# A change to a kernel

A Trainium2 kernel in raw Bass. Each change is traced through the code before it is run; then its result is given, and at the end why.

## The inputs

The reference program's inputs, by name, type and shape:

~~~text
L0_attn_x: float32 [1, 2048, 128]
L0_attn_w_down_q: float32 [64, 128]
L0_attn_w_down_kv: float32 [64, 128]
L0_attn_w_up_q: float32 [1024, 64]
L0_attn_w_up_k: float32 [1024, 64]
L0_attn_w_up_v: float32 [1024, 64]
L0_attn_w_out: float32 [128, 1024]
L0_attn_ln_scale: float32 [128]
L0_attn_ln_bias: float32 [128]
L0_ffn_Wg: float32 [16, 128]
L0_ffn_W1: float32 [16, 128, 128]
L0_ffn_b1: float32 [16, 128]
L0_ffn_W2: float32 [16, 128, 128]
L0_ffn_b2: float32 [16, 128]
L0_ffn_W3: float32 [16, 128, 128]
L0_ffn_b3: float32 [16, 128]
L1_attn_W_dkv: float32 [128, 32]
L1_attn_W_uk: float32 [32, 512]
L1_attn_W_uv: float32 [32, 512]
L1_attn_W_dq: float32 [128, 64]
L1_attn_W_uq: float32 [64, 512]
L1_attn_W_qr: float32 [64, 256]
L1_attn_W_kr: float32 [128, 32]
L1_attn_W_out: float32 [512, 128]
L1_attn_idx_wq: float32 [128, 256]
L1_attn_idx_wk: float32 [128, 64]
L1_attn_idx_w: float32 [4]
L1_attn_raw_delta: float32 [16]
L1_ffn_t_emb: float32 [4, 128]
L1_ffn_sw1: float32 [128, 256]
L1_ffn_sb1: float32 [256]
L1_ffn_sw3: float32 [128, 256]
L1_ffn_sb3: float32 [256]
L1_ffn_sw2: float32 [256, 128]
L1_ffn_sb2: float32 [128]
L1_ffn_w1: float32 [8, 128, 128]
L1_ffn_b1: float32 [8, 128]
L1_ffn_w2: float32 [8, 128, 128]
L1_ffn_b2: float32 [8, 128]
~~~

## The kernel

This version passes the check below. Parts that the changes do not touch are left out, as marked.

~~~python
import math
from contextlib import ExitStack
import numpy as np
import concourse.bass as bass
from concourse import mybir
F32 = mybir.dt.float32
F16 = mybir.dt.float16
BF16 = mybir.dt.bfloat16
U16 = mybir.dt.uint16
U32 = mybir.dt.uint32
ALU = mybir.AluOpType
ACT = mybir.ActivationFunctionType
AX = mybir.AxisListType
P = 128
T = 2048
NT = T // P
D = 128
CH = 512
NCH = T // CH
LN_EPS = 1e-5
H0 = 16
DH0 = 64
# ... lines 23 to 27 left out
ROUTE_SCALE = 2.5
H1 = 8
DH1 = 64
CKV = 32
CQ = 64
ROPE1 = 32
HALF1 = ROPE1 // 2
NIDX = 4
KTS = 96
LW = 64
FAR = KTS - LW
SCALE1 = float((DH1 + ROPE1) ** -0.5)
E1 = 8
HS = 256
HR = 128
class Order:
    def __init__(self, eng, sem):
        self.eng, self.sem, self.n = eng, sem, 0
    def mark(self, ins):
        ins.then_inc(self.sem, 1)
        self.n += 1
    def wait(self):
        self.eng.wait_ge(self.sem, self.n)
    def link(self, ins):
        self.mark(ins)
        self.wait()
def inverse_root(dve, own, work, var_ready, std_ready, k):
    stats, mv, var, std, rec, t, rstd = work
    dve.wait_ge(std_ready, k + 1)
    own.link(dve.reciprocal(rec[:], std[:]))
    own.link(dve.tensor_tensor(t[:], rec[:], rec[:], ALU.mult))
    own.link(dve.tensor_tensor(t[:], t[:], var[:], ALU.mult))
    own.link(dve.tensor_scalar(t[:], t[:], -0.5, 1.5, ALU.mult, ALU.add))
    own.link(dve.tensor_tensor(rstd[:], rec[:], t[:], ALU.mult))
def layer_norm(dve, own, src, dst, work, var_ready, std_ready, k, normed=None):
# ... lines 63 to 72 left out
        ins = dve.tensor_scalar(dst[:, i, :], src[:, i, :], mv[:, i, 0:1], rstd[:, i:i + 1], ALU.subtract, ALU.mult)
# ... lines 74 to 79 left out
def norm_work(sb, tag):
    return (sb(f"stats{tag}", [P, NT, 6], F32), sb(f"mv{tag}", [P, NT, 2], F32),
            *(sb(f"{n}{tag}", [P, NT], F32) for n in ("var", "std", "rec", "newton", "rstd")))
def allocators(nc, ctx):
    return (lambda n, s, d: ctx.enter_context(nc.sbuf_tensor(n, s, d)),
            lambda n, s, d: ctx.enter_context(nc.psum_tensor(n, s, d)),
            lambda n: ctx.enter_context(nc.semaphore(n)))
def latents(nc, dram, x, ident, keep):
    with ExitStack() as ctx:
        sb, ps, sem = allocators(nc, ctx)
# ... lines 90 to 97 left out
        work = norm_work(sb, "0")
# ... lines 99 to 122 left out
            def _(act):
                def high_half(i):
                    w = keep[weights[i]]
                    act.wait_ge(w_in[i % 2], 16 * (i // 2 + 1))
                    act.activation(w[:], stage[i % 2][:, 0:w.shape[1]], ACT.Copy).then_inc(w_high, 1)
                high_half(0)
                high_half(1)
                for k in range(2):
                    act.wait_ge(var0, k + 1)
                    act.activation(work[3][:], work[2][:], ACT.Sqrt).then_inc(std0, 1)
                for i in range(2, len(weights)):
                    high_half(i)
# ... lines 135 to 164 left out
            def _(pool):
                for i, w in enumerate(weights):
                    cols = slice(0, keep[w].shape[1])
                    pool.wait_ge(w_high, i + 1)
                    pool.tensor_tensor(keep[w][LAT0:P, :], stage[i % 2][LAT0:P, cols], keep[w][LAT0:P, :],
                                       ALU.subtract).then_inc(w_split, 1)
                pool.wait_ge(xh_ready, 1)
                pool.wait_ge(w_split, len(weights))
                pool.tensor_tensor(x[:], x[:], xa[:], ALU.add)
# ... lines 174 to 191 left out
KPAIR = KT0 // 2
STEPS = NCH * KPAIR
ALL = H0 * STEPS
QT = CH // P
VW = 2 * DH0 + 1
LAG = 4
SLOTS = 5
WIDE = 3
SCORES = 3
AUX = 3
ROPED = 4
QRING = 4
def rope_at(kind, h, c):
    g = NCH * h + c
    if kind == "k":
        return max(STEPS * (h - 1) - 5 + KPAIR * c, 1) if h else -24 + c
    return max(KPAIR * g - 17, -9 if g == 1 else 0) if g else -25
def aux_units():
    plan = []
    for h in range(H0):
        for c in range(NCH):
            g, end = NCH * h + c, KPAIR * (NCH * h + c + 1) + LAG
            for kind in "kq":
                plan += [(rope_at(kind, h, c), "rope", (kind, h, c, part)) for part in range(2)]
            plan += [(KPAIR * g - 12.5 + n / 2, "max", (g, n)) for n in range(NCH * QT)]
            plan += [(KPAIR * g - 3.5, "shift", g), (end, "norm", g)]
            plan += [(end + 1.5, "turn", g), (end + 3, "out", g)] if h % 2 else []
        plan += [(STEPS * h - 15 + 2 * i, "v", (h, i)) for i in range(2)]
    return sorted(plan, key=lambda w: w[0])
def in_step(plan, st):
    if st < 0:
        return [w[1:] for w in plan if w[0] < 0]
    if st == ALL:
        return [w[1:] for w in plan if w[0] >= ALL]
    return [w[1:] for w in plan if st <= w[0] < st + 1]
def heads(nc, dram, x, keep):
    with ExitStack() as ctx:
        sb, ps, sem = allocators(nc, ctx)
# ... lines 230 to 258 left out
        def chunk(kind, h, c):
            return (ka[h % 2], kb[h % 2], slice(c * CH, (c + 1) * CH)) if kind == "k" else (
                qa[(NCH * h + c) % QRING], qb[(NCH * h + c) % QRING], slice(0, CH))
        with nc.Block() as block:
            @block.gpsimd
            def _(pool):
                def rope_low(r):
                    kind, h, c = ropes[r]
                    a, b, cols = chunk(kind, h, c)
                    dst = a if kind == "k" else b
                    pool.wait_ge(hi_ready, r + 1)
                    pool.tensor_tensor(dst[0:LAT0, cols], roped[r % ROPED][0:LAT0, :], a[0:LAT0, cols], ALU.subtract
                                       ).then_inc(lo_ready, 1)
                def low_half(n):
                    slot, wide = n % SLOTS, n % WIDE
                    pool.wait_ge(probs_ready, 2 * n + 2)
                    pool.tensor_tensor(probs_lo[:, slot], probs[:, wide], probs_hi[:, slot], ALU.subtract
                                       ).then_inc(low_ready, 1)
# ... lines 277 to 285 left out
                def high_halves(r):
                    kind, h, c = ropes[r]
                    a, b, cols = chunk(kind, h, c)
                    act.wait_ge(aux_free, unit_no["rope", (kind, h, c, 1)] + 1)
                    if kind == "k":
                        act.activation(b[0:LAT0, cols], roped[r % ROPED][0:LAT0, :], ACT.Copy)
                    act.activation(a[:, cols], roped[r % ROPED][:], ACT.Copy).then_inc(hi_ready, 1)
                def exponentials(n):
                    slot, wide = n % SLOTS, n % WIDE
                    if n >= SLOTS:
                        act.wait_ge(probs_used, n - SLOTS + 1)
                    if n >= WIDE:
                        act.wait_ge(low_ready, n - WIDE + 1)
                    for i in range(2):
                        tile = 2 * n + i
                        bank = scores[tile % SCORES][:]
                        act.wait_ge(scores_ready, tile + 1)
                        act.activation(probs_hi[:, slot, i], bank, ACT.Exp, scale=float(DH0) ** -0.5)
                        act.activation(probs[:, wide, i], bank, ACT.Exp, scale=float(DH0) ** -0.5).then_inc(probs_ready, 1)
# ... lines 305 to 312 left out
            def _(dve):
# ... lines 314 to 355 left out
                def negated_maxima(g):
                    dve.wait_ge(aux_free, unit_no["max", (g, NCH * QT - 1)] + 1)
                    dve.tensor_reduce(shift[g % 2][:], part_max[g % 2][:], AX.X, ALU.max, negate=True
                                      ).then_inc(shift_ready, 1)
                def normalise(g):
                    sums = acc[g % 2][:, 0:QT * (DH0 + 1)].rearrange("p (t c) -> p t c", c=DH0 + 1)
                    c, m = g % NCH, g // NCH % 2
                    dve.wait_ge(probs_used, KPAIR * (g + 1))
                    dve.reciprocal(inv[g % 2][:].unsqueeze(2), sums[:, :, DH0:DH0 + 1]).then_inc(inv_ready, 1)
                    dve.wait_ge(inv_ready, g + 1)
                    dve.tensor_tensor(heads_out[:, QT * c:QT * c + QT, m, :], sums[:, :, 0:DH0],
                                      inv[g % 2][:].unsqueeze(2).broadcast_to([P, QT, DH0]), ALU.mult
                                      ).then_inc(norm_ready, 1)
# ... lines 369 to 379 left out
            def _(pe):
                def fill(kind, arg):
# ... lines 382 to 425 left out
                    ins.then_inc(aux_full, 1)
                def score(n, i):
                    g, h, tile = n // KPAIR, n // STEPS, 2 * n + i
                    if n % KPAIR == 0 and i == 0:
# ... lines 430 to 478 left out
        sb, _, sem = allocators(nc, ctx)
# ... lines 480 to 495 left out
    def turn():
        for c in range(NCH):
            if c >= 2:
                pe.wait_ge(added, c - 1)
            for j in range(4):
                t = 4 * c + j
                ins = pe.transpose(bank[c % 2][:, j * P:(j + 1) * P], yT[:, t * P:(t + 1) * P], ident[:])
            ins.then_inc(turned, 1)
    def add():
        for c in range(NCH):
            dve.wait_ge(turned, c + 1)
            rows = x[:, 4 * c:4 * c + 4, :].rearrange("p t d -> p (t d)")
            dve.tensor_tensor(rows, rows, bank[c % 2][:], ALU.add).then_inc(added, 1)
    return turn if dve is None else add
RING0 = 4
BIAS_AT = 2
DOWN_LAG = 3
def layer0_experts(nc, dram, x, ident):
    with ExitStack() as ctx:
        sb, ps, sem = allocators(nc, ctx)
# ... lines 516 to 540 left out
        work = norm_work(sb, "1")
# ... lines 542 to 555 left out
        def every_expert(eng, body):
            for e in range(RING0):
                body(e, e, True)
            with eng.Fori(1, E0 // RING0 - 1) as quad:
                for m in range(RING0):
                    body(quad * RING0 + m, m, True)
            for m in range(RING0):
                body(E0 - RING0 + m, m, m + 2 < RING0)
        SMALL = 3
        with nc.Block() as block:
# ... lines 566 to 569 left out
                def load(e, m):
                    for j, n in enumerate(("e0_w1", "e0_w3", "e0_w2")):
                        sp.dma_start(w[m][:, j, :], dram[n][bass.ds(e, 1), :, :].rearrange("a d i -> (a d) i")
                                     ).then_inc(w_in[m], 16)
                    sp.dma_start(b13[m][:], dram["e0_b13"][bass.ds(e, 1), :, :].rearrange("a i j -> (a i) j")
                                 ).then_inc(w_in[m], 16)
                def expert(e, m, ahead):
                    if not known(e, RING0):
                        sp.wait_ge(down_full, (e - RING0 + 1) * NCH)
                    load(e, m)
# ... lines 580 to 594 left out
                def split(e, m):
                    act.wait_ge(w_in[m], (e - m) * (64 // RING0) + 64)
                    if not known(e, RING0):
                        act.wait_ge(down_full, (e - RING0 + 1) * NCH)
                    act.activation(w_hi[m][:], w[m][:], ACT.Copy).then_inc(w_hi_ready, 1)
                def high(n, c):
                    act.wait_ge(hid_ready, n + 1)
                    if not known(n, NCH):
                        act.wait_ge(down_full, n - NCH + 1)
                    act.activation(hid_hi[c][:], hid[c % 2][:], ACT.Copy).then_inc(hi_ready, 1)
# ... lines 605 to 632 left out
                def split(e, m):
                    pool.wait_ge(w_hi_ready, e + 1)
                    pool.tensor_tensor(w_lo[m][:], w[m][:], w_hi[m][:], ALU.subtract).then_inc(w_lo_ready, 1)
                def expert(e, m, ahead):
                    for c in range(NCH):
                        n = e * NCH + c
                        pool.wait_ge(hi_ready, n + 1)
                        if not known(n, NCH):
                            pool.wait_ge(down_full, n - NCH + 1)
                        pool.tensor_tensor(hid_lo[c][:], hid[c % 2][:], hid_hi[c][:], ALU.subtract
                                           ).then_inc(lo_ready, 1)
                        if c == 1 and ahead:
                            split(e + 2, (m + 2) % RING0)
# ... lines 646 to 653 left out
                def top8(values):
                    for t in range(NT):
                        own.mark(dve.max(top[:, t, :], values[:, t, :]))
                    own.wait()
                    for t in range(NT):
                        own.mark(dve.max_index(at[:, t, :], top[:, t, :], values[:, t, :]))
                    own.wait()
                    own.link(dve.tensor_copy(atf[:], at[:]))
                def mark(mask, n, count):
                    places = iota[:, 0:n].unsqueeze(1).broadcast_to([P, NT, n])
                    for k in range(count):
                        own.link(dve.tensor_tensor(hit[:, :, 0:n] if k else mask, places,
                                                   atf[:, :, k:k + 1].broadcast_to([P, NT, n]), ALU.is_equal))
                        if k:
                            own.link(dve.tensor_tensor(mask, mask, hit[:, :, 0:n], ALU.add))
# ... lines 669 to 687 left out
                def add_biases():
                    for c in range(NCH):
                        dve.wait_ge(bias_full, c + 1)
                        rows = x[:, 4 * c:4 * c + 4, :].rearrange("p t d -> p (t d)")
                        dve.tensor_tensor(rows, rows, bank[c % 2][:], ALU.add).then_inc(bias_added, 1)
                    dve.wait_ge(bias_added, NCH)
                def add_down(n, c, e):
                    dve.wait_ge(down_full, n + 1)
                    if not (isinstance(n, int) and n < NCH):
                        dve.wait_ge(down_added, n - NCH + 1)
                    for j in range(4):
                        t = 4 * c + j
                        ins = dve.scalar_tensor_tensor(x[:, t, :], down[c % 2][:, j, :], s[:, t, bass.ds(e, 1)],
                                                       x[:, t, :], ALU.mult, ALU.add)
                    ins.then_inc(down_added, 1)
# ... lines 703 to 719 left out
            def _(pe):
# ... lines 721 to 749 left out
                def put_down(n, c, m):
                    pe.wait_ge(lo_ready, n + 1)
                    if not known(n, 2):
                        pe.wait_ge(down_added, n - 1)
                    for j in range(4):
                        tokens, out = slice(j * P, (j + 1) * P), down[c % 2][:, j, :]
                        pe.matmul(out, hid_hi[c][:, tokens], w_hi[m][:, 2, :], start=True, stop=False)
                        pe.matmul(out, hid_hi[c][:, tokens], w_lo[m][:, 2, :], start=False, stop=False)
                        ins = pe.matmul(out, hid_lo[c][:, tokens], w_hi[m][:, 2, :], start=False, stop=True)
                    ins.then_inc(down_full, 1)
                def expert(e, m, ahead):
                    pe.wait_ge(w_lo_ready, e + 1)
                    for c in range(NCH):
# ... lines 763 to 768 left out
                        for j, out in ((0, up[c % 2]), (1, gate[c % 2])):
                            pe.matmul(out[:], w_hi[m][:, j, :], xn_hi[:, cols], start=True, stop=False)
                            pe.matmul(out[:], w_hi[m][:, j, :], xn_lo[:, cols], start=False, stop=False)
                            ins = pe.matmul(out[:], w_lo[m][:, j, :], xn_hi[:, cols], start=False, stop=True)
                        ins.then_inc(up_full, 1)
                        if not known(n, DOWN_LAG):
# ... lines 775 to 780 left out
KW = CKV + ROPE1
QW = 2 * ROPE1 + CKV
NQ = H1 * ROPE1
GROUP = 16
NG = P // GROUP
HALF = NG // 2
WIN = 2 * P
SC = WIN + P
SPIN = 2
SOFT = 4
def index_width(t):
    return KTS if t == 0 else t * P + P - LW
def rotate(eng, own, dst, mu, cos, sin, turned, swapped):
    own.mark(eng.tensor_tensor(turned, mu, cos, ALU.mult))
    lo, hi = slice(0, HALF1), slice(HALF1, ROPE1)
    last = lambda ap, cols: ap[(slice(None),) * (ap.ndim - 1) + (cols,)]
    own.mark(eng.tensor_tensor(last(swapped, lo), last(mu, hi), last(sin, lo), ALU.mult))
    own.mark(eng.tensor_tensor(last(swapped, hi), last(mu, lo), last(sin, hi), ALU.mult))
    own.wait()
    return eng.tensor_tensor(dst, turned, swapped, ALU.add)
def projections1(nc, dram, x, ident, keep):
    with ExitStack() as ctx:
        sb, ps, sem = allocators(nc, ctx)
        xnT = sb("a1_xnT", [P, T], F32)
        wkvr = sb("wkvr", [P, KW], F32)
        wdq = sb("a1_wdq", [P, CQ], F32)
        wuq = sb("wuq", [DH1, H1, CQ], F32)
# ... lines 808 to 820 left out
        cqT = spare[0:CQ, :]
        near_key = spare[:, 0:NT * KW].rearrange("p (t k) -> p t k", k=KW)
        work = norm_work(sb, "2")
        bank = [ps(f"a1_bank{i}", [P, CH], F32) for i in range(4)]
# ... lines 825 to 837 left out
        jobs += [("nout", i) for i in range(2)] + [("near", c) for c in range(NCH)]
        by_vector = lambda kind, i: kind in ("ki", "qi") or (kind == "q" and i % 2 == 1)
        free_no = {j: n + 1 for n, j in enumerate(j for j in jobs if not by_vector(*j))}
        hi_no = {j: n + 1 for n, j in enumerate(j for j in jobs if j[0] in ("ki", "qi"))}
        low_no = {j: n + 1 for n, j in enumerate(j for j in jobs if by_vector(*j))}
        PARTS = 1 + NT // SOFT
# ... lines 844 to 848 left out
        with nc.Block() as block:
            @block.sync
            def _(sp):
                for dst, src in loads:
                    sp.dma_start(dst if isinstance(dst, bass.AP) else dst[:], dram[src]).then_inc(w_in, 16)
                sp.wait_ge(keep["rows_ready"], 1)
                sp.dma_start(keep["table"].rearrange("(t p) d -> p t d", p=P), rows[:]).then_inc(keep["table_out"], 16)
                sp.wait_ge(keep["table_out"], 16)
            @block.scalar
            def _(act):
                act.wait_ge(var, 1)
                act.activation(work[3][:], work[2][:], ACT.Sqrt).then_inc(std, 1)
                def drain(n):
                    kind, i = jobs[n]
                    src = bank[n % 4]
                    copies = {
# ... lines 865 to 875 left out
                        "nout": lambda: [(nout[:, 4 * i:4 * i + 4, :],
                                          src[0:CKV, :].rearrange("c (h n) -> c h n", h=4))],
                        "near": lambda: [(near[:, P + i * CH:P + (i + 1) * CH], src[0:KW, :])],
                    }
                    kv = src[:].rearrange("p (t k) -> p t k", k=KW)
                    act.wait_ge(full, n + 1)
                    for out, in_ in copies[kind]():
                        ins = act.activation(out, in_, ACT.Copy, scale=SCALE1 if kind == "wqq" else 1.0)
                    ins.then_inc(hi_ready if kind in ("ki", "qi") else free, 1)
                for n, job in enumerate(jobs):
                    if job[0] in ("ki", "qi") or job in free_no:
                        drain(n)
                    for k in begin.get(job, []):
                        act.wait_ge(free, free_no[("q", SOFT * k - 2) if k else ("kv", 1)])
                        if k:
# ... lines 891 to 893 left out
                        act.activation(soft(e, k), soft(e, k), ACT.Exp, scale=-1.0).then_inc(e_ready, 1)
                    for k in finish.get(job, []):
                        act.wait_ge(u_ready, k + 1)
                        act.activation(soft(u, k), soft(u, k), ACT.Ln).then_inc(ln_ready, 1)
            @block.vector
            def _(dve):
# ... lines 900 to 902 left out
                def new_keys():
                    dve.wait_ge(mu_ready, 1)
                    dve.tensor_copy(rows[:, :, CKV:], mu_k[:]).then_inc(keep["rows_ready"], 1)
                    dve.wait_ge(w_in, len(loads) * 16)
                    own.mark(dve.tensor_copy(near_key[:, :, ROPE1:], rows[:, :, 0:CKV]))
                    rotate(dve, own, near_key[:, :, 0:ROPE1], mu_k[:], cos_k[:], sin_k[:], soft(e, 0), soft(u, 0)
                           ).then_inc(near_ready, 1)
                for n, (kind, i) in enumerate(jobs):
# ... lines 911 to 916 left out
                    elif kind == "qi":
                        low = qi[DH1:, i // NCH, (i % NCH) * CH:(i % NCH + 1) * CH]
                        dve.wait_ge(hi_ready, hi_no[kind, i])
                        dve.tensor_tensor(low, src[DH1:, :], low, ALU.subtract).then_inc(low_free, 1)
                    elif kind == "q" and i % 2:
                        dve.wait_ge(full, n + 1)
                        dve.tensor_copy(QN[:, i, :, ROPE1:ROPE1 + CKV],
                                        src[:, 0:H1 * CKV].rearrange("p (h c) -> p h c", h=H1))
                        dve.tensor_copy(QN[:, i, :, 0:ROPE1], src[:, H1 * CKV:].rearrange("p (h r) -> p h r", h=H1)
                                        ).then_inc(low_free, 1)
                    for k in begin.get((kind, i), []):
                        dve.wait_ge(e_ready, k + 1)
                        own.link(dve.tensor_scalar(soft(u, k), soft(e, k), 1.0, None, ALU.add))
                        dve.scalar_tensor_tensor(soft(e, k), soft(u, k), -1.0, soft(e, k), ALU.add, ALU.subtract
                                                 ).then_inc(u_ready, 1)
                    for k in finish.get((kind, i), []):
                        dve.wait_ge(ln_ready, k + 1)
                        own.link(dve.tensor_tensor(soft(u, k), soft(u, k), soft(e, k), ALU.subtract))
                        dve.scalar_tensor_tensor(pre(k), pre(k), 0.0, soft(u, k), ALU.max, ALU.add
                                                 ).then_inc(mu_ready, 1)
                        if k == 0:
                            new_keys()
            @block.tensor
            def _(pe):
                def fill(n):
# ... lines 942 to 953 left out
                    elif kind == "kv":
                        for j in range(8):
                            t = 8 * i + j
                            ins = mm(b[:, j * KW:(j + 1) * KW], xnT[:, t * P:(t + 1) * P], wkvr[:])
                    elif kind == "cq":
                        ins = mm(b[0:CQ, :], wdq[:], xnT[:, cols])
# ... lines 960 to 972 left out
                    else:
                        for j in range(4):
                            ins = pe.transpose(b[0:KW, j * P:(j + 1) * P], near_key[:, 4 * i + j, :], ident[:])
                    ins.then_inc(full, 1)
                for n, (kind, i) in enumerate(jobs):
                    if n < NCH:
                        pe.wait_ge(normed, n + 1)
                    if n == NCH:
                        pe.wait_ge(w_in, len(loads) * 16)
                        pe.wait_ge(free, NCH)
                    if (kind, i) == ("q", 0):
                        pe.wait_ge(free, free_no["wqq", 0])
                    if (kind, i) == ("near", 0):
                        pe.wait_ge(near_ready, 2)
                    fill(n)
RING = 3
PLACES = 6
A_SLOT = 24
EARLY = 3
EARLY_SLOTS = A_SLOT - 2
RANK_SLOTS = NT * NG + NG
RANK_OPS = 1 + 3 * (FAR // 8)
RANK_FIXED = 64
Q_SLOTS = (0, 3, 4, 7)
def index_schedule():
    slots = {}
    steps = []
    for n in range(NT + 1):
        idx = [("idx", n, i) for i in range(len(index_chunks(n)) * NIDX)] if n < NT else []
        rank = [("rank", n - 1, i) for i in range(RANK_OPS)] if n else []
        work = [w for i in range(len(idx) + len(rank)) for w in (idx[i:i + 1] + rank[i:i + 1])]
        if n < EARLY:
            for i, w in enumerate(work):
                slots.setdefault((n * len(work) + i) * EARLY_SLOTS // (EARLY * len(work)), []).append(w)
        else:
            steps += work
    cost = lambda w: (index_width(w[1]) if w[0] == "rank" else 0 if w[2] % NIDX == 0 else
                      min(CH, index_width(w[1]) - w[2] // NIDX * CH)) + RANK_FIXED
    total, done, shares = sum(map(cost, steps)), 0, RANK_SLOTS - EARLY_SLOTS
    slot, scored = 0, {}
    for w in steps:
        slot = max(slot, done * shares // total)
        if w[0] == "idx":
            scored[w[1]] = slot
        else:
            slot = max(slot, scored.get(w[1], -1) + 1)
        slots.setdefault(EARLY_SLOTS + slot, []).append(w)
        done += cost(w)
    return slots
def selected_schedule(slot, ranking):
    j = slot - A_SLOT
    group = lambda kind, j: [(kind, j // NG, j % NG)] if 0 <= j < NT * NG else []
    before = [w[1:] for w in ranking.get(slot - 1, []) if w[0] == "idx"]
    t, c, y = j // NG, (j + 1) // NG - 1, (j + 1) // NG - 2
    sums = {2: [("p", c, 0)], 3: [("p", c, 2), ("p", c, 4)], 4: [("ctx", c, 0)], 6: [("p", c, 1), ("p", c, 3)],
            7: [("p", c, 5), ("ctx", c, 1)]}
    work = [("relu", *w) for w in before]
    work += group("score", j - 1)
    work += [("q", 0, i) for i in range(4)] if j == 0 else []
    work += [("y", y, 0)] if (j + 1) % NG == 0 and 0 <= y < NT else []
    work += group("far", j) + group("max", j - 2) + group("exp", j - 3)
    work += [("q", t + 1, Q_SLOTS.index(j % NG))] if j % NG in Q_SLOTS and 0 <= t < NT - 1 else []
    work += group("den", j - 4) + group("norm", j - 5)
    work += sums.get((j + 1) % NG, []) if 0 <= c < NT else []
    work += [("sum", *w) for w in before]
    work += ranking.get(slot, [])
    work += [("spin", k, 0) for k in range(NT // SPIN)] if j == -2 else []
    ahead = j + 2
    work += [("keys", ahead // NG, ahead % NG // HALF)] if ahead % HALF == 0 and 0 <= ahead < NT * NG else []
    return work
def index_chunks(t):
    return [(lo, min(lo + CH, index_width(t))) for lo in range(0, index_width(t), CH)]
def selected_attention(nc, dram, x, ident, keep):
    with ExitStack() as ctx:
        sb, ps, sem = allocators(nc, ctx)
        rows, QN, near, nout, qi, ki_hi, ki_lo, mask = (
            keep[n] for n in ("rows", "queries", "near_keys", "nout", "qi", "ki_hi", "ki_lo", "mask"))
        index = [sb(f"index{i}", [P, T], F32) for i in range(2)]
        relu = [sb(f"relu{i}", [P, CH], F32) for i in range(1, NIDX)]
        top = sb("a1_top", [P, 8], F32)
        place = sb("place", [P, FAR], U32)
        placeT = [sb(f"placeT{i}", [P, FAR], U32) for i in range(PLACES)]
        far = [sb(f"far{i}", [P, 32, KW], F32) for i in range(RING)]
        turned = sb("far_turned", [P, 16, ROPE1], F32)
        swapped = sb("far_swapped", [P, 16, ROPE1], F32)
        angle = far[RING - 1][:].rearrange("p i k -> p (i k)").rearrange("p (a t r) -> p a t r", a=4, t=NT)
        qT = [sb(f"qT{i}", [KW, 2, 32, 4, H1], F32) for i in range(2)]
        farT = sb("farT", [KW, 2, 4, P], F32)
        probs = sb("a1_probs", [P, NG, SC], F32)
        probsT = sb("a1_probsT", [P, 3, NG, P], F32)
        biggest = sb("biggest", [P, NG], F32)
        den = sb("a1_den", [P, NG], F32)
        ctxT = sb("ctxT", [CKV, H1, P], F32)
        score = [ps(f"a1_score{i}", [P, CH], F32) for i in range(3)]
        turn = [ps(f"a1_turn{i}", [P, CH], F32) for i in range(2)]
        idx = [ps(f"a1_idx{i}", [P, CH], F32) for i in range(2)]
        ctxp = ps("a1_ctx", [CKV, CH], F32)
        (idx_full, relu_ready, summed, own_sem, place_ready, keys_ready, turn_full, turn_free, score_full, first_ready,
         shift_ready, exp_ready, den_ready, normed, ctx_full, ctx_copied) = (sem("a1_" + n) for n in (
             "idx_full", "relu_ready", "summed", "own2", "place_ready", "keys_ready", "turn_full", "turn_free",
             "score_full", "first_ready", "shift_ready", "exp_ready", "den_ready", "normed_p", "ctx_full", "ctx_copied"))
        far_in = [[sem(f"far_in{i}{half}") for half in range(2)] for i in range(RING)]
        mask_in, y_added, angles_in, queries_ready = (sem(n) for n in ("mask_in", "y_added", "angles_in",
                                                                       "queries_ready"))
        sums_done = lambda n: n - (n + NIDX - 1) // NIDX
        ranking = index_schedule()
        schedule = [w for slot in range(A_SLOT + (NT + 1) * NG) for w in selected_schedule(slot, ranking)]
        TURNS = ("q", "far", "p", "y")
        order = [w for w in schedule if w[0] in TURNS]
        turn_no = {w: n + 1 for n, w in enumerate(order)}
        free_no = {w: n + 1 for n, w in enumerate(w for w in order if w[0] != "y")}
        idx_no = {w: n + 1 for n, w in enumerate(w for w in schedule if w[0] == "idx")}
        with nc.Block() as block:
            @block.sync
            def _(sp):
                for j, n in enumerate(("cos_q", "sin_q", "cos_near", "sin_near")):
                    sp.dma_start(angle[:, j], dram[n]).then_inc(angles_in, 16)
                sp.wait_ge(score_full, NG)
                sp.dma_start(mask[:], dram["mask"]).then_inc(mask_in, 16)
            @block.gpsimd
            def _(pool):
                pool.wait_ge(keep["table_out"], 16)
                for t in range(NT):
                    m = t % RING
                    pool.wait_ge(place_ready, t + 1)
                    if t == RING - 1:
                        pool.wait_ge(queries_ready, 2 * NT // SPIN)
                    if t >= RING:
                        pool.wait_ge(ctx_full, 2 * (t - RING + 1))
                    for i in range(32):
                        pool.indirect_dma_start(far[m][:, i, :], None, keep["table"],
                                                bass.IndirectOffsetOnAxis(ap=placeT[t % PLACES][:, i:i + 1], axis=0)
                                                ).then_inc(far_in[m][i // 16], 16)
            @block.scalar
            def _(act):
                def empty_turn(kind, t, i):
                    n = turn_no[kind, t, i]
                    src = turn[n % 2]
                    act.wait_ge(turn_full, n)
                    if kind == "q":
                        if t >= 2:
                            act.wait_ge(score_full, (t - 1) * NG)
                        heads = slice(4 * (i % 2), 4 * (i % 2) + 4)
                        ins = act.activation(qT[t % 2][:, i // 2, :, :, heads].rearrange("k i a h -> k h a i"),
                                             src[0:KW, :].rearrange("k (h a i) -> k h a i", h=4, a=4), ACT.Copy)
                    elif kind == "far":
                        if NG * t + i >= 2:
                            act.wait_ge(score_full, NG * t + i - 1)
                        ins = act.activation(farT[:, i % 2, :, :], src[0:KW, :].rearrange("k (i l) -> k i l", i=4),
                                             ACT.Copy)
                    elif kind == "p":
                        if t >= 1:
                            act.wait_ge(ctx_full, 2 * (t - 1) + i % 2 + 1)
                        ins = act.activation(probsT[:, i // 2, HALF * (i % 2):HALF * (i % 2) + HALF, :],
                                             src[:].rearrange("p (g l) -> p g l", g=HALF), ACT.Copy)
                    ins.then_inc(turn_free, 1)
                for kind, t, i in schedule:
                    if kind in TURNS and kind != "y":
                        empty_turn(kind, t, i)
                    elif kind == "relu":
                        n = idx_no["idx", t, i]
                        lo, hi = index_chunks(t)[i // NIDX]
                        act.wait_ge(idx_full, n)
                        h, values = i % NIDX, index[t % 2][:, lo:hi]
                        if h and n > NIDX:
                            act.wait_ge(summed, sums_done(n - NIDX))
                        elif h == 0 and t >= 2 and i == 0:
                            act.wait_ge(place_ready, t - 1)
                        act.activation(relu[h - 1][:, 0:hi - lo] if h else values, idx[n % 2][:, 0:hi - lo], ACT.Relu
                                       ).then_inc(relu_ready, 1)
                        if h == 0:
                            act.wait_ge(relu_ready, n)
                            act.activation(values, values, ACT.Copy, scale=keep["idx_w"][:, 0:1]
                                           ).then_inc(first_ready, 1)
                    elif kind == "exp":
                        n = t * NG + i
                        act.wait_ge(shift_ready, n + 1)
                        if t >= 1 and i % HALF == 0:
                            act.wait_ge(turn_full, turn_no["p", t - 1, 4 + i // HALF])
                        act.activation(probs[:, i, :], score[n % 3][:, 0:SC], ACT.Exp, bias=biggest[:, i:i + 1],
                                       accum_out=den[:, i:i + 1]).then_inc(exp_ready, 1)
                    elif kind == "norm":
                        row = probs[:, i, :]
                        act.wait_ge(den_ready, t * NG + i + 1)
                        act.activation(row, row, ACT.Copy, scale=den[:, i:i + 1]).then_inc(normed, 1)
                    elif kind == "ctx":
                        act.wait_ge(ctx_full, 2 * t + i + 1)
                        if t >= 1:
                            act.wait_ge(turn_full, turn_no["y", t - 1, 0])
                        half = ctxT[:].rearrange("c h (a i) -> c i a h", a=4)[:, 16 * i:16 * i + 16]
                        sums = ctxp[:].rearrange("c (i a h) -> c i a h", a=4, h=H1)
                        for a in range(4):
                            ins = act.activation(half[:, :, a], sums[:, :, a], ACT.Copy)
                        ins.then_inc(ctx_copied, 1)
            @block.vector
            def _(dve):
                own = Order(dve, own_sem)
                def rank(t, i):
# ... lines 1171 to 1177 left out
                    elif i % 3 == 1:
                        own.wait()
                        own.mark(dve.max(top[:], values))
                    elif i % 3 == 2:
                        own.wait()
# ... lines 1183 to 1186 left out
                    else:
# ... lines 1188 to 1192 left out
                        dve.transpose(placeT[t % PLACES][:], place[:]).then_inc(place_ready, 1)
                for kind, t, i in schedule:
                    if kind == "rank":
                        rank(t, i)
# ... lines 1197 to 1210 left out
                    elif kind == "keys":
                        m = t % RING
                        dve.wait_ge(far_in[m][i], (t // RING + 1) * 256)
                        every = lambda ap: ap[:].unsqueeze(1).broadcast_to([P, 16, ROPE1])
                        part = far[m][:, 16 * i:16 * i + 16, CKV:]
                        if t or i:
                            dve.wait_ge(keys_ready, 2 * t + i)
# ... lines 1218 to 1221 left out
                    elif kind == "spin":
# ... lines 1223 to 1226 left out
                        for i, first in enumerate((ROPE1 + CKV, 0)):
# ... lines 1228 to 1231 left out
                            rotate(dve, own, QN[:, tiles, :, first:first + ROPE1], mu_q, cos, sin, *buffers
                                   ).then_inc(queries_ready, 1)
                    elif kind == "max":
                        n = t * NG + i
                        dve.wait_ge(score_full, n + 1)
                        if t >= 1:
                            dve.wait_ge(exp_ready, n - NG + 1)
                        dve.tensor_reduce(biggest[:, i:i + 1], score[n % 3][:, 0:SC], AX.X, ALU.max, negate=True
                                          ).then_inc(shift_ready, 1)
                    elif kind == "y":
                        n = turn_no[kind, t, i]
                        dve.wait_ge(turn_full, n)
                        dve.tensor_tensor(x[:, t, :], x[:, t, :], turn[n % 2][:, 0:P], ALU.add).then_inc(y_added, 1)
                    elif kind == "den":
                        dve.wait_ge(exp_ready, t * NG + i + 1)
                        dve.reciprocal(den[:, i:i + 1], den[:, i:i + 1]).then_inc(den_ready, 1)
            @block.tensor
            def _(pe):
                def fill_turn(kind, t, i):
                    n = turn_no[kind, t, i]
                    b = turn[n % 2]
                    before = order[n - 3] if n > 2 else None
                    if before and before[0] == "y":
                        pe.wait_ge(y_added, before[1] + 1)
                    elif before:
                        pe.wait_ge(turn_free, free_no[before])
                    if kind == "q" and i == 0:
                        pe.wait_ge(queries_ready, 2 * (t // SPIN) + 2)
                    if kind == "far" and i % HALF == 0:
                        pe.wait_ge(keys_ready, 2 * t + i // HALF + 1)
                    if kind == "p":
                        pe.wait_ge(normed, t * NG + HALF * (i % 2 + 1))
                    if kind == "y":
                        pe.wait_ge(ctx_copied, 2 * t + 2)
                    for j in range(4):
                        out = b[:, j * P:(j + 1) * P]
                        if kind == "q":
                            first = (i // 2) * ROPE1
                            ins = pe.transpose(out[0:KW, :], QN[:, t, 4 * (i % 2) + j, first:first + KW], ident[:])
                        elif kind == "far":
                            ins = pe.transpose(out[0:KW, :], far[t % RING][:, 4 * i + j, :], ident[:])
                        elif kind == "p":
                            g = HALF * (i % 2) + j
                            ins = pe.transpose(out, probs[:, g, (i // 2) * P:(i // 2 + 1) * P], ident[:])
                    if kind == "y":
                        for h in range(H1):
                            ins = pe.matmul(b[:, 0:P], ctxT[:, h, :], nout[:, h, :], start=(h == 0),
                                            stop=(h == H1 - 1))
                    ins.then_inc(turn_full, 1)
                def scores(t, g):
                    n = t * NG + g
                    b = score[n % 3]
                    pe.wait_ge(turn_free, max(free_no["q", t, 3], free_no["far", t, g]))
                    if n >= 3:
                        pe.wait_ge(exp_ready, n - 2)
                    if t == 1 and g == 0:
                        pe.wait_ge(mask_in, 16)
                    pe.matmul(b[:, 0:SC], keep["unit"][:].bitcast(BF16), mask[:, g, :].bitcast(BF16), start=True,
                              stop=False, skip_group_check=True)
                    pe.matmul(b[:, 0:WIN], qT[t % 2][:, 0, 4 * g:4 * g + 4].rearrange("k i a h -> k (i a h)"),
                              near[:, t * P:t * P + WIN], start=False, stop=False, skip_group_check=True)
                    for j in range(4):
                        ins = pe.matmul(b[32 * j:32 * j + 32, WIN:SC], qT[t % 2][:, 1, 4 * g + j].rearrange("k a h -> k (a h)"),
                                        farT[:, g % 2, j, :], start=False, stop=(j == 3), skip_group_check=True)
                    ins.then_inc(score_full, 1)
                def sums(t, c):
                    pe.wait_ge(turn_free, free_no["p", t, 4 + c])
                    if t >= 1 or c:
                        pe.wait_ge(ctx_copied, 2 * t + c)
                    out = ctxp[:]
                    parts = [1] if t == 0 else [0, 1]
                    for part in parts:
                        pe.matmul(out, rows[:, t - 1 + part, 0:CKV],
                                  probsT[:, part, HALF * c:HALF * c + HALF, :].rearrange("p g l -> p (g l)"),
                                  start=(part == parts[0]), stop=False, skip_group_check=True)
                    for i in range(16 * c, 16 * c + 16):
                        cols = slice((i % 4) * 32, (i % 4 + 1) * 32)
                        ins = pe.matmul(ctxp[:, (i % 16) * 32:(i % 16 + 1) * 32], far[t % RING][:, i, 0:CKV],
                                        probsT[:, 2, i // 4, cols], start=False, stop=(i % 16 == 15),
                                        skip_group_check=True)
                    ins.then_inc(ctx_full, 1)
                for kind, t, i in schedule:
                    if kind in TURNS:
                        fill_turn(kind, t, i)
                    elif kind == "score":
                        scores(t, i)
                    elif kind == "ctx":
                        sums(t, i)
                    elif kind == "idx":
                        n = idx_no[kind, t, i]
# ... lines 1322 to 1325 left out
                        if n > 2:
                            pe.wait_ge(relu_ready, n - 2)
                        pe.matmul(out, qi[:, h, queries], ki_hi[:, lo:hi], start=True, stop=False)
                        pe.matmul(out, qi[0:DH1, h, queries], ki_lo[:, lo:hi], start=False, stop=True
                                  ).then_inc(idx_full, 1)
def layer1_attention(nc, dram, x, ident):
    with ExitStack() as ctx:
        sb, _, sem = allocators(nc, ctx)
        keep = {
            "rows": sb("rows", [P, NT, KW], F32),
            "queries": sb("queries", [P, NT, H1, QW], F32),
            "near_keys": sb("near_keys", [KW, P + T], F32),
            "nout": sb("nout", [CKV, H1, D], F32),
            "qi": sb("qi", [P, NIDX, T], F16),
# ... lines 1340 to 1343 left out
            "cap": sb("cap", [P, P], F32),
            "mask": sb("mask", [P, NG, SC], U16),
            "unit": sb("unit", [P, P], U16),
            "cos_far": sb("cos_far", [P, ROPE1], F32),
# ... lines 1348 to 1355 left out
PRIME = 11
HASH_OFF = 7919
CLASS = T // E1
KS = HS // P
CLASS_EXPERTS = [[(r * PRIME + k * HASH_OFF) % E1 for k in range(TOPK1)] for r in range(E1)]
def layer1_experts(nc, dram, x, ident):
    with ExitStack() as ctx:
        sb, ps, sem = allocators(nc, ctx)
# ... lines 1364 to 1379 left out
        work = norm_work(sb, "3")
# ... lines 1381 to 1392 left out
        SHARED = NCH * KS
        ROUTED = E1 * TOPK1
        with nc.Block() as block:
            @block.sync
            def _(sp):
                for dst, src in loads:
                    sp.dma_start(dst[:], dram[src]).then_inc(w_in, 16)
                rows = dram["out"].rearrange("(t p) d -> p t d", p=P)
                for c in range(NCH):
                    sp.wait_ge(out_ready, c + 1)
                    sp.dma_start(rows[:, 4 * c:4 * c + 4, :], x[:, 4 * c:4 * c + 4, :]).then_inc(out_done, 16)
                sp.wait_ge(out_done, NCH * 16)
# ... lines 1405 to 1426 left out
            def _(dve):
# ... lines 1428 to 1431 left out
                def shared_out(c):
                    dve.wait_ge(hid_used, (c + 1) * KS)
                    dve.tensor_scalar(yT[:, c * CH:(c + 1) * CH], down[c % 2][:], sb2[:], 0.5, ALU.add, ALU.mult
                                      ).then_inc(down_read, 1)
                for n in range(SHARED):
# ... lines 1437 to 1439 left out
                    dve.scalar_tensor_tensor(hid[n % 2][:], gate[n % 2][:], sb13[:, 1, n % KS:n % KS + 1],
                                             silu[n % 2][:], ALU.add, ALU.mult).then_inc(hid_ready, 1)
                    if n >= KS and n % KS == 0:
                        shared_out(n // KS - 1)
                shared_out(NCH - 1)
# ... lines 1445 to 1453 left out
            def _(pe):
# ... lines 1455 to 1478 left out
                def fall(n):
# ... lines 1480 to 1483 left out
                    else:
# ... lines 1485 to 1487 left out
                        w, width = w2[:, CLASS_EXPERTS[r][k], :], CLASS
                    if k == 0 and out >= 2:
                        pe.wait_ge(down_read, out - 1)
                    ins = pe.matmul(down[out % 2][:, 0:width], w, hid[n % 2][:, 0:width], start=(k == 0),
# ... lines 1492 to 1500 left out
def build(nc, dram):
    with ExitStack() as ctx:
        sb, _, _ = allocators(nc, ctx)
        x = sb("x", [P, NT, D], F32)
        ident = sb("ident", [P, P], F32)
        layer0_attention(nc, dram, x, ident)
        layer0_experts(nc, dram, x, ident)
        layer1_attention(nc, dram, x, ident)
        layer1_experts(nc, dram, x, ident)
def tables():
# ... lines 1511 to 1517 left out
    t["cos0"] = np.ascontiguousarray(np.tile(cos, (4, 1)))
    t["sin0"] = np.ascontiguousarray(np.tile(np.concatenate([-sin, sin], 0), (2, 1)))
    theta = (1.0 / 10000.0 ** (2.0 * np.arange(HALF1, dtype=f32) / f32(ROPE1))).astype(np.float64)
    place = np.arange(T)
    def turn(steps, scale=1.0):
        c, s = scale * np.cos(np.outer(steps, theta)), scale * np.sin(np.outer(steps, theta))
        return np.concatenate([c, c], 1).astype(f32), np.concatenate([-s, s], 1).astype(f32)
# ... lines 1525 to 1528 left out
    t["cos_far"], t["sin_far"] = (np.tile(v, (4, 1)) for v in turn(LW + np.arange(FAR)))
# ... lines 1530 to 1543 left out
    t["iota"] = np.tile(np.arange(E0, dtype=f32), (P, 1))
    return t
def layouts(a):
# ... lines 1547 to 1549 left out
    def up(w, order):
        w = w.reshape(H0, DH0, LAT0)[:, order, :].transpose(2, 0, 1)
        return twice(twice(w, 2).reshape(LAT0, H0 * P), 0)
    m = {
# ... lines 1554 to 1578 left out
        "idx_w": np.tile(a["L1_attn_idx_w"], (P, 1)),
# ... lines 1580 to 1591 left out
def kernel(**inputs):
# ... lines 1593 to 1598 left out
    for name, a in host.items():
        a = np.ascontiguousarray(a)
        arrays["in_" + name] = a
        dram[name] = nc.dram_tensor("in_" + name, a.shape, mybir.dt.from_np(a.dtype), kind="ExternalInput").ap()
    dram["out"] = nc.dram_tensor("out_0", (T, D), F32, kind="ExternalOutput").ap()
    dram["key_table"] = nc.dram_tensor("key_table", (T, KW), F32, kind="Internal").ap()
# ... lines 1605 to 1608 left out
~~~

## The check

Each version is built for the chip and then run in the instruction-level simulator with its race detector on. The run must end, and the outputs must be finite and agree with the reference within bounds. A version can fail by a data race, a semaphore race, a deadlock, NaN or inf, wrong values, a read of memory that it has not written, or a refusal by the build. The simulator fills memory that was never written with NaN and refuses most reads of bytes that still belong to an earlier tile.

## Change 1, to the kernel above

~~~diff
--- before.py
+++ after.py
@@ -993,7 +993,7 @@
 RANK_SLOTS = NT * NG + NG
 RANK_OPS = 1 + 3 * (FAR // 8)
 RANK_FIXED = 64
-Q_SLOTS = (0, 3, 4, 7)
+Q_SLOTS = (1, 4, 5, 7)
 def index_schedule():
     slots = {}
     steps = []
@@ -1023,17 +1023,17 @@
     j = slot - A_SLOT
     group = lambda kind, j: [(kind, j // NG, j % NG)] if 0 <= j < NT * NG else []
     before = [w[1:] for w in ranking.get(slot - 1, []) if w[0] == "idx"]
-    t, c, y = j // NG, (j + 1) // NG - 1, (j + 1) // NG - 2
+    t, c, y = j // NG, j // NG - 1, j // NG - 2
     sums = {2: [("p", c, 0)], 3: [("p", c, 2), ("p", c, 4)], 4: [("ctx", c, 0)], 6: [("p", c, 1), ("p", c, 3)],
             7: [("p", c, 5), ("ctx", c, 1)]}
     work = [("relu", *w) for w in before]
-    work += group("score", j - 1)
+    work += group("score", j - 2)
     work += [("q", 0, i) for i in range(4)] if j == 0 else []
-    work += [("y", y, 0)] if (j + 1) % NG == 0 and 0 <= y < NT else []
-    work += group("far", j) + group("max", j - 2) + group("exp", j - 3)
+    work += [("y", y, 0)] if j % NG == 0 and 0 <= y < NT else []
+    work += group("far", j) + group("max", j - 3) + group("exp", j - 4)
     work += [("q", t + 1, Q_SLOTS.index(j % NG))] if j % NG in Q_SLOTS and 0 <= t < NT - 1 else []
-    work += group("den", j - 4) + group("norm", j - 5)
-    work += sums.get((j + 1) % NG, []) if 0 <= c < NT else []
+    work += group("den", j - 5) + group("norm", j - 6)
+    work += sums.get(j % NG, []) if 0 <= c < NT else []
     work += [("sum", *w) for w in before]
     work += ranking.get(slot, [])
     work += [("spin", k, 0) for k in range(NT // SPIN)] if j == -2 else []
@@ -1057,7 +1057,7 @@
         swapped = sb("far_swapped", [P, 16, ROPE1], F32)
         angle = far[RING - 1][:].rearrange("p i k -> p (i k)").rearrange("p (a t r) -> p a t r", a=4, t=NT)
         qT = [sb(f"qT{i}", [KW, 2, 32, 4, H1], F32) for i in range(2)]
-        farT = sb("farT", [KW, 2, 4, P], F32)
+        farT = sb("farT", [KW, 3, 4, P], F32)
         probs = sb("a1_probs", [P, NG, SC], F32)
         probsT = sb("a1_probsT", [P, 3, NG, P], F32)
         biggest = sb("biggest", [P, NG], F32)
@@ -1076,7 +1076,7 @@
                                                                        "queries_ready"))
         sums_done = lambda n: n - (n + NIDX - 1) // NIDX
         ranking = index_schedule()
-        schedule = [w for slot in range(A_SLOT + (NT + 1) * NG) for w in selected_schedule(slot, ranking)]
+        schedule = [w for slot in range(A_SLOT + (NT + 1) * NG + 1) for w in selected_schedule(slot, ranking)]
         TURNS = ("q", "far", "p", "y")
         order = [w for w in schedule if w[0] in TURNS]
         turn_no = {w: n + 1 for n, w in enumerate(order)}
@@ -1116,9 +1116,10 @@
                         ins = act.activation(qT[t % 2][:, i // 2, :, :, heads].rearrange("k i a h -> k h a i"),
                                              src[0:KW, :].rearrange("k (h a i) -> k h a i", h=4, a=4), ACT.Copy)
                     elif kind == "far":
-                        if NG * t + i >= 2:
-                            act.wait_ge(score_full, NG * t + i - 1)
-                        ins = act.activation(farT[:, i % 2, :, :], src[0:KW, :].rearrange("k (i l) -> k i l", i=4),
+                        n = NG * t + i
+                        if n >= 3:
+                            act.wait_ge(score_full, n - 2)
+                        ins = act.activation(farT[:, n % 3, :, :], src[0:KW, :].rearrange("k (i l) -> k i l", i=4),
                                              ACT.Copy)
                     elif kind == "p":
                         if t >= 1:
@@ -1292,7 +1293,7 @@
                               near[:, t * P:t * P + WIN], start=False, stop=False, skip_group_check=True)
                     for j in range(4):
                         ins = pe.matmul(b[32 * j:32 * j + 32, WIN:SC], qT[t % 2][:, 1, 4 * g + j].rearrange("k a h -> k (a h)"),
-                                        farT[:, g % 2, j, :], start=False, stop=(j == 3), skip_group_check=True)
+                                        farT[:, n % 3, j, :], start=False, stop=(j == 3), skip_group_check=True)
                     ins.then_inc(score_full, 1)
                 def sums(t, c):
                     pe.wait_ge(turn_free, free_no["p", t, 4 + c])
~~~

### Trace

1. The hunks, in order.
- `Q_SLOTS` becomes `(1, 4, 5, 7)`: the places of the "q" turns for tile t+1.
- In `selected_schedule`, `t, c, y` use `j // NG`, and score, max, exp, den and norm each move one slot later. "y" and `sums` key on `j % NG`. This touches the order of PE, ACT and DVE work, banks `score[0..2]`, `turn[0..1]` and `ctxp`, and every semaphore numbered from `schedule`.
- `farT` goes from 2 to 3 places, +2048 bytes per partition.
- `schedule` runs one slot longer.
- The "far" drain writes `farT[:, n % 3]` and waits for `score_full` n-2.
- `scores` reads `farT[:, n % 3]`.

2. `Q_SLOTS`. For t=0, q(1,0..3) falls at j=1,4,5,7, and score(1,0) at j=10. A middle case, t=5: q(6,0) at j=41, q(6,3) at j=47, score(6,0), n=48, at j=50. Last, t=14: q(15,3) at j=119, score n=120 at j=122. `Q_SLOTS.index` gives 0..3 once each, and tile 0 still has its four at j=0.
Is q(t+1,0) drained before its release can arrive? At t=5 the drain of tile 6 needs `score_full` 40, from score n=39, at j=41. The list places `group("score", j - 2)` ahead of the q item in the same slot, so PE issues score 39 before the transpose q(6,0). Score 39 needs far 39 (j=39) and exp 36 (j=40), both earlier on ACT. The q question closes.

3. The score, max and exp chain. Score n is at j=n+2, max n at n+3, exp n at n+4, den n+5, norm n+6. Score bank n%3 is released by `pe.wait_ge(exp_ready, n - 2)`, which is exp n-3, at j=n+1. For n=3: exp 0 at j=4, score 3 at j=5. For n=127: exp 124 at j=128, score at 129. Max waits `score_full` n+1 and exp waits `shift_ready` n+1, so no two engines are in one score bank together. `biggest[:, i]` is rewritten after `exp_ready` n-7, meaning exp n-8 is complete. `den[:, i]` goes exp n, reciprocal n through `den_ready`, norm n, then exp n+8 at j=n+12, behind its half's wait for a "p" turn that itself waited for `normed`.

4. May exp overwrite `probs` before its transposes are done? For t=1, exp n=8 is at j=12 and waits for turn p(0,4). Now c=0 when j=8..15, so p(0,0) is at j=10, p(0,2) and p(0,4) at 11, ctx(0,0) at 12, p(0,1) and p(0,3) at 14, p(0,5) and ctx(0,1) at 15. Exp n=12 at j=16 waits for p(0,5), at j=15. Both producers are earlier in the list, and the waits name the last transpose of each half. That order is kept: 0,2,4 and 1,3,5. The Trainium skill's tensor engine page says matmuls start and complete in program order, so the count covers the earlier transposes too.

5. Are normalised rows ready? p(t,0) waits `normed` 8t+4; norm 3 is at j=9 and p(0,0) at 10. p(0,1) waits `normed` 8; norm 7 is at j=13 and p(0,1) at 14. For t=15, norm 127 is at j=133 and p(15,1) at 134. Closed by the wait in `fill_turn` and reachable.

6. Context and "y". `sums(t, c)` waits for p(t,4+c) in `turn_free`, then `ctx_copied` 2t+c. y(0) is at j=16 and needs `ctx_copied` 2, from ctx(0,1) at j=15. ctx(1,0) at j=20 waits for y(0)'s `turn_full`, at 16, before rewriting `ctxT`. `probsT` of tile 1 waits for the matching half of ctx(0). Turn banks alternate by `n % 2`, and `order[n - 3]` is turn n-2, so the release is derived from the new order, with `y_added` used if it was a "y".

7. Range. `A_SLOT + (NT + 1) * NG + 1` is 161, so the last slot is 160, j=136. There `j % NG` is 0 and y=15, so the last "y" is included. c=16 is refused by `0 <= c < NT`. At j=0..7, c=-1 and y=-2 are refused. All 128 scores, 96 p turns and 16 y turns appear.

8. `farT`. The drain of n waits `score_full` n-2, so scores 0..n-3 are complete. Place n%3 was last read by score n-3. n=3: score 0 at j=2, far 3 at j=3. n=8 writes place 2; score 5, the previous reader, is at j=7. n=127: place 1, score 124 at j=126. The reader in `scores` has `n = t * NG + g` and waits for `free_no["far", t, g]`, so writer and reader agree across tile boundaries, where `g % 3` would have differed.

9. Is there a cycle with the index work? Every wait traced so far names an earlier item. The exception is inside one slot of idx items: PE waits for `relu_ready` n-2 and the relus come one slot later, with `summed` n-4 produced on DVE after max, y and den. Now y(t) stands at j=8t+16. A cycle through it would need idx N, relu N-2 and sum N-6 all from one slot, that is, seven idx items together. The late total is about 278,000 cost units over 114 slots, about 2,440 each. Alternating idx and rank pairs of tile 4 cost 576 to 1,088, giving at most about four idx items a slot. Early slots hold about one or two. Seven is not reached. Max needs a score from the slot before, issued ahead of that slot's idx items, as its lag is still one.

10. Gather ring. Gather t waits `ctx_full` 2(t-2), which is ctx(t-3,1), at j=8t-9. Its consumer keys(t,0) is at j=8t-2. For t=3: 15 against 22. The last, t=15: 111 against 118. No wait points forward. The second mask load waits `score_full` 8, at j=9; score 8 is at j=10 and waits `mask_in` 16. Parts of `rank` are left out. If its placeT reuse waits for gather t-6, that hangs on ctx(t-9,1) at slot 8t-33 counted from the start; rank 9 ends near slot 68 against 39, so one slot of delay is harmless there.

11. Space, in bytes per partition. `x`, `ident`: 8704. Kept: rows 4096, queries 49152, near 8704, nout 4096, qi 16384, cap 512, mask 6144, unit 256, two far angle tables 256: 89600. Key halves, if both F16 over T: 8192. This stage: index 16384, relu 6144, top/place/placeT 928, far 24576, turned/swapped 4096, qT 16384, farT 6144, probs 12288, probsT 12288, biggest/den 64, ctxT 4096: 103392. The sum is 209888. The Trainium skill's SBUF page gives about 208 KiB usable, leaving about 2,900. The declarations at lines 1340 to 1343 are left out, so a small uncertainty stays; `idx_w` needs only four columns. The total fits unless an unseen tensor is above about 3 KiB.

12. Weighing. The riskiest new access is the ACT write of `farT[:, n % 3]` while PE may still be reading; `act.wait_ge(score_full, n - 2)` closes it. The slot shift is uniform for the score chain and its users, the final slot is present, and counts are rebuilt from the new order. Apart from the idx waits of step 9, no printed line gives a race, a forward wait or a wrong place. The remaining doubt is the tight space sum. The forecast is that the version passes.

Verdict before the run: it passes the check (chance of passing: 88 in 100).

### Result

The version passed the check. It also gave the right result on a Trainium2 chip.

## Why change 1 passed

A near version deadlocked:

~~~text
DeadlockException: Deadlock detected!
simulate(): machine quiescent with 15 timeline(s) still parked — deadlock:
  Core 0: ACT waits for PE, PE waits for ACT.
  The program has branches, so an instruction said to be still to come may never run.
  Core 0: ACT is stuck at I-36719 (Activation, kernel.py:1116): a1_score_full (Sem186) is 63 and must be >= 64. PE I-41489 (Matmult, kernel.py:1295) would add 1, but comes 10 instructions after I-41477, where PE is stuck; 64 more instructions would add to it.
[cut]
~~~

From that version to this one:

~~~diff
--- before.py
+++ after.py
@@ -994,5 +994,5 @@
 RANK_OPS = 1 + 3 * (FAR // 8)
 RANK_FIXED = 64
-Q_SLOTS = (0, 3, 4, 7)
+Q_SLOTS = (1, 4, 5, 7)
 def index_schedule():
     slots = {}
~~~

The easiest break is the drain of a "q" turn: `act.wait_ge(score_full, (t - 1) * NG)`. For q(9,0) it needs 64, that is score n=63, which `group("score", j - 2)` puts at j=65. `Q_SLOTS = (1, 4, 5, 7)` puts q(9,0) at j=65 too, after that score in the list.

With `(0, 3, 4, 7)` it stands at j=64, one slot before the score. ACT then stops with `a1_score_full` at 63, as the message says. Being one slot early is harmless only if PE can walk on to the score. Between them stand the idx items of slot 88. Recounting `index_schedule` puts four there: the last three of tile 12 and the first of tile 13. Under `pe.wait_ge(relu_ready, n - 2)` the third needs the relu of the first, which ACT has in slot 89, behind its stuck drain. So PE is likely parked at that wait at I-41477, ten instructions before I-41489; the message does not name PE's semaphore. The rule comes from the code: in-order lists with crossed waits. Before this change the score was at `j - 1`, so score 63 stood at j=64, ahead of q(9,0), and the old places were safe.

The trace in hindsight. Step 2 decided it: "PE issues score 39 before the transpose q(6,0)" is the order that the near version loses. It did not say what would happen one slot earlier; the idx waits of step 9 complete that cycle. Recounted: late cost 278,208 over 114 slots, about 2,440 each; 209,888 bytes in step 11. Step 9's limit of seven holds for the passing order, where only "y" blocks the sums; with q ahead of its score, three idx items were enough. Step 10 rested on left-out `rank` lines, step 11 on unseen declarations; the pass settles the fit and this schedule's progress in the simulator, and the reported chip run gave the right result.

To carry over. When a hand-made schedule delays a producer by a slot, recompute the place of every drain that waits for it. If a drain now precedes its producer, check whether the instructions between them on the producer's engine need later work from the waiting engine.
